# A change to a kernel

A Trainium2 kernel in Tile. Each change is traced through the code before it is run; then its result is given, and at the end why.

## The inputs

From the reference program:

~~~python
kernel_name = 'mk_gnn_resnorm_d1_gnn_r8_b32963'
def setup_inputs(seed: int=0):
    np.random.seed(seed)
    _w = jnp.asarray
    def _rec_inputs():
        import jax
        import jax.numpy as jnp
        _gk = jax.random.key(seed)
        x = -0.000202 + 1 * jax.random.normal(jax.random.fold_in(_gk, 1), (6250, 128), jnp.float32)
        src = jax.random.randint(jax.random.fold_in(_gk, 2), (100000,), 0, 6250, jnp.int32)
        dst = jax.random.randint(jax.random.fold_in(_gk, 3), (100000,), 0, 6250, jnp.int32)
        _o = jnp.argsort(dst, stable=True)
        src = src[_o]
        dst = dst[_o]
        edge_attr_4 = 0.000714719 + 1.00021 * jax.random.normal(jax.random.fold_in(_gk, 11), (100000, 4), jnp.float32)
        return (x, src, dst, edge_attr_4)
    x, src, dst, edge_attr_4 = _rec_inputs()
    def _L0_gnn_setup():
        import jax, jax.numpy as jnp
        import numpy as np
        N = 6250
        E = 100000
        H = 128
        ED = 4
        def layer_norm(x, g, b, eps=1e-05):
            mu = jnp.mean(x, axis=-1, keepdims=True)
            var = jnp.mean(jnp.square(x - mu), axis=-1, keepdims=True)
            return (x - mu) * jax.lax.rsqrt(var + eps) * g + b
        key = jax.random.key(seed)
        ks = jax.random.split(key, 12)
        def lin(k, fan_in, fan_out):
            bound = 1.0 / np.sqrt(fan_in)
            kw, kb = jax.random.split(k)
            W = jax.random.uniform(kw, (fan_in, fan_out), minval=-bound, maxval=bound, dtype=jnp.float32)
            b = jax.random.uniform(kb, (fan_out,), minval=-bound, maxval=bound, dtype=jnp.float32)
            return (W, b)
        node_features = jax.random.normal(ks[0], (N, H), dtype=jnp.float32)
        edge_index = jax.random.randint(ks[1], (2, E), 0, N, dtype=jnp.int32)
        edge_features = jax.random.normal(ks[2], (E, ED), dtype=jnp.float32)
        mW1, mb1 = lin(ks[3], 2 * H + ED, H)
        mW2, mb2 = lin(ks[4], H, H)
        uW1, ub1 = lin(ks[5], 2 * H, H)
        uW2, ub2 = lin(ks[6], H, H)
        ln_g = jnp.ones((H,), dtype=jnp.float32)
        ln_b = jnp.zeros((H,), dtype=jnp.float32)
        return {'node_features': node_features, 'edge_features': edge_features, 'mW1': mW1, 'mb1': mb1, 'mW2': mW2, 'mb2': mb2, 'uW1': uW1, 'ub1': ub1, 'uW2': uW2, 'ub2': ub2, 'ln_g': ln_g, 'ln_b': ln_b, 'edge_index': edge_index}
    _L0_gnn_all = _L0_gnn_setup()
    _L0_gnn_in = {k: v for k, v in _L0_gnn_all.items() if k in ('mW1', 'mb1', 'mW2', 'mb2', 'uW1', 'ub1', 'uW2', 'ub2', 'ln_g', 'ln_b')}
    del _L0_gnn_all
    return {'x': x, 'src': src, 'dst': dst, 'edge_attr_4': edge_attr_4, 'L0_gnn_mW1': _L0_gnn_in['mW1'], 'L0_gnn_mb1': _L0_gnn_in['mb1'], 'L0_gnn_mW2': _L0_gnn_in['mW2'], 'L0_gnn_mb2': _L0_gnn_in['mb2'], 'L0_gnn_uW1': _L0_gnn_in['uW1'], 'L0_gnn_ub1': _L0_gnn_in['ub1'], 'L0_gnn_uW2': _L0_gnn_in['uW2'], 'L0_gnn_ub2': _L0_gnn_in['ub2'], 'L0_gnn_ln_g': _L0_gnn_in['ln_g'], 'L0_gnn_ln_b': _L0_gnn_in['ln_b']}
~~~

## The kernel

This version passes the check below.

~~~python
from contextlib import ExitStack
import concourse.bass as bass
import concourse.tile as tile
from concourse import mybir
from concourse.masks import make_identity
from concourse._compat import with_exitstack
F32 = mybir.dt.float32
I32 = mybir.dt.int32
U8 = mybir.dt.uint8
AF = mybir.ActivationFunctionType
OP = mybir.AluOpType
AX = mybir.AxisListType
ENG = mybir.EngineType
PSUM = bass.MemoryType.PSUM
DRAM = bass.MemoryType.DRAM
P = 128
EPS = 1e-5
IN_RANGE = "indices of nodes, which the reference takes to be in range"
@with_exitstack
def kernel_body(
    ctx: ExitStack,
    tc: tile.TileContext,
    x: bass.AP,
    src: bass.AP,
    dst: bass.AP,
    edge_attr: bass.AP,
    mW1: bass.AP,
    mb1: bass.AP,
    mW2: bass.AP,
    mb2: bass.AP,
    uW1: bass.AP,
    ub1: bass.AP,
    uW2: bass.AP,
    ub2: bass.AP,
    ln_g: bass.AP,
    ln_b: bass.AP,
    out: bass.AP,
):
    nc = tc.nc
    N, H = x.shape
    E, ED = edge_attr.shape
    assert H == P and mW1.shape[0] == 2 * H + ED
    NT = -(-N // P)
    NP = NT * P
    G = 8
    GE = G * P
    NG = -(-E // GE)
    assert NG <= P
    W = 96
    NW = NP + W
    K1 = W + ED
    RB = 14
    AHEAD = 4
    LEAD = 2
    RAW = 5
    NQ = 4
    NM = 4
    BT = 4
    NC = 10
    EC = E // NC
    EQ = 80
    EJ = EC // EQ
    assert NG % RB == 0 and EC * NC == E and EJ * EQ == EC
    consts = ctx.enter_context(tc.tile_pool(name="consts", bufs=1))
    dram = ctx.enter_context(tc.tile_pool(name="dram", bufs=1, space=DRAM))
    fixed = ctx.enter_context(tc.tile_pool(name="fixed", bufs=1, space=PSUM))
    def groups(n, g):
        return [(i, min(g, n - i)) for i in range(0, n, g)]
    def bcast(name, row):
        t = consts.tile([P, H], F32, name=name)
        nc.sync.dma_start(t, row.rearrange("(o f) -> o f", o=1).to_broadcast([P, H]))
        return t
    batches = []
    for i0, n in groups(NT - 2, BT):
        batches.append((i0, n, (i0 + n) * P * E // (N * GE) + 1))
    batches.append((NT - 2, 2, NG))
    edges = ExitStack()
    edges.enter_context(tc.manual_schedule(engines={ENG.SP}))
    gath = edges.enter_context(tc.tile_pool(name="gath", bufs=AHEAD + 2))
    work = edges.enter_context(tc.tile_pool(name="edge", bufs=2))
    ps = edges.enter_context(tc.tile_pool(name="edge_ps", bufs=2, space=PSUM))
    def wide():
        return ps.tile([P, G, P], F32, name="pre")
    def narrow():
        return ps.tile([P, 2 * P], F32, name="pt")
    tables = ExitStack()
    tpool = tables.enter_context(tc.tile_pool(name="tables", bufs=1, side="right"))
    def by_group(a, pad):
        t = tpool.tile([P, GE], I32, name="list", bufs=2)
        full, rest = divmod(E, GE)
        low = full // 32 * 32
        if rest:
            nc.vector.memset(t[low:NG], pad)
        nc.sync.dma_start(t[:low], a[: low * GE].rearrange("(p j) -> p j", j=GE))
        for k in range(low, full):
            nc.sync.dma_start(t[k : k + 1], a[k * GE : (k + 1) * GE].rearrange("(o j) -> o j", o=1))
        if rest:
            nc.sync.dma_start(
                t[full : full + 1, :rest], a[full * GE :].rearrange("(o j) -> o j", o=1)
            )
        return t[:NG]
    def by_lane_now(g):
        t = consts.tile([P, G], I32, name=f"src{g}")
        nc.sync.dma_start(t, src[g * GE : (g + 1) * GE].rearrange("(i p) -> p i", p=P))
        return t
    src_0 = by_lane_now(0)
    x_sb = tpool.tile([P, NT, H], F32, name="x_sb")
    nf = N // P
    w1 = consts.tile([P, 2, H], F32, name="w1")
    src_l = by_group(src, 0)
    nc.scalar.dma_start(w1, mW1[: 2 * H].rearrange("(s k) f -> k s f", k=P))
    if N % P:
        nc.vector.memset(x_sb[:, nf, :], 0.0)
    for k, (i0, n) in enumerate(groups(nf, G)):
        eng = nc.sync if k % 2 else nc.scalar
        eng.dma_start(
            x_sb[:, i0 : i0 + n, :], x[i0 * P : (i0 + n) * P].rearrange("(i p) c -> p i c", p=P)
        )
    if N % P:
        nc.sync.dma_start(x_sb[: N - nf * P, nf, :], x[nf * P :])
    dst_l = by_group(dst, N)
    b1 = bcast("b1", mb1)
    mv = []
    for k in range(NM):
        t = consts.tile([K1, H], F32, name=f"mv{k}")
        nc.sync.dma_start(t[W:], mW1[2 * H :])
        mv.append(t)
    ident = consts.tile([P, P], F32, name="ident")
    make_identity(nc, ident)
    w_row_i = consts.tile([P, W], I32, name="w_row_i")
    nc.gpsimd.iota(w_row_i, pattern=[[1, W]], base=0, channel_multiplier=0)
    held_ps = fixed.tile([P, W + H], F32, name="held_ps")
    w_row, b_b = held_ps[:, :W], held_ps[:, W:]
    nc.vector.tensor_copy(w_row, w_row_i)
    p_col_i = consts.tile([P, 1], I32, name="p_col_i")
    nc.gpsimd.iota(p_col_i, pattern=[[0, 1]], base=0, channel_multiplier=1)
    p_col = consts.tile([P, 1], F32, name="p_col")
    nc.vector.tensor_copy(p_col, p_col_i)
    p_next = consts.tile([W, 1], F32, name="p_next")
    nc.vector.tensor_scalar(p_next, p_col[:W], 1.0, None, op0=OP.add)
    ones = consts.tile([P, P], F32, name="ones")
    nc.vector.memset(ones, 1.0)
    eps = consts.tile([P, 1], F32, name="eps")
    nc.vector.memset(eps, EPS)
    acc = consts.tile([P, NW], F32, name="acc")
    deg = consts.tile([1, NW], F32, name="deg")
    deg_g = consts.tile([W, NG], F32, name="deg_g")
    src_i = consts.tile([P, NG, G], I32, name="src_i")
    rel = consts.tile([P, NG, G], F32, name="rel")
    base_p = consts.tile([P, NG], F32, name="base_p")
    base_i = consts.tile([1, NG], I32, name="base_i")
    bad_i = consts.tile([1, 1], I32, name="bad_i")
    def by_lane(to, of):
        pt = wide()
        for i in range(G):
            nc.tensor.transpose(pt[:, i, :NG], of[:, i * P : (i + 1) * P], ident[:NG, :NG])
        nc.vector.tensor_copy(to.rearrange("c g i -> c i g"), pt[:, :, :NG])
    def to_row(col, n):
        pt = narrow()
        nc.tensor.transpose(pt[0:1, :n], col, ident[:n, :n])
        return pt[0:1, :n]
    src_n = work.tile([P, GE], F32, name="s")[:NG]
    nc.vector.tensor_copy(src_n, src_l)
    by_lane(src_i, src_n)
    def destination_lists():
        base_c = work.tile([NG, 1], F32, name="base_c", bufs=1)
        nc.vector.tensor_copy(base_c, dst_l[:, 0:1])
        rel_n = work.tile([P, GE], F32, name="s")[:NG]
        nc.vector.tensor_scalar(rel_n, dst_l, base_c, None, op0=OP.subtract)
        near_n = work.tile([P, GE], F32, name="s")[:NG]
        nc.vector.tensor_scalar(near_n, rel_n, float(W), -1.0, op0=OP.min, op1=OP.max)
        near_u = tpool.tile([NG, GE], U8, name="near_u")
        nc.vector.tensor_scalar(near_u, near_n, 1.0, None, op0=OP.add)
        nc.sync.dma_start(near_d[:, :], near_u)
        by_lane(rel, rel_n)
        base_f = work.tile([1, NG], F32, name="base_f", bufs=1)
        row = to_row(base_c, NG)
        nc.vector.tensor_copy(base_f, row)
        nc.vector.tensor_copy(base_i, row)
        p_b = narrow()
        nc.tensor.matmul(p_b[:, :NG], ones[0:1, :], base_f, start=True, stop=True)
        nc.vector.tensor_scalar(base_p, p_b[:, :NG], p_col, None, op0=OP.add)
        far = work.tile([NG, 2], F32, name="far", bufs=1)
        nc.vector.tensor_reduce(far[:, 0:1], rel_n, AX.X, OP.max)
        nc.vector.tensor_reduce(far[:, 1:2], rel_n, AX.X, OP.min)
        mid = (W - 1) / 2
        nc.vector.tensor_scalar(far, far, -mid, None, op0=OP.add)
        nc.vector.tensor_mul(far, far, far)
        nc.vector.tensor_reduce(far[:, 0:1], far, AX.X, OP.max)
        farthest = work.tile([1, 1], F32, name="farthest", bufs=1)
        nc.vector.tensor_reduce(farthest, to_row(far[:, 0:1], NG), AX.X, OP.max)
        bad = work.tile([1, 2], F32, name="bad", bufs=1)
        nc.vector.tensor_scalar(bad[:, 0:1], farthest, mid * mid, None, op0=OP.is_gt)
        below = work.tile([1, NG], F32, name="below", bufs=1)
        nc.vector.memset(below, 0.0)
        for i0, n, g in batches[:-1]:
            nc.vector.memset(below[:, g:], float((i0 + n) * P))
        nc.vector.tensor_sub(below, below, base_f)
        nc.vector.tensor_reduce(bad[:, 1:2], below, AX.X, OP.max)
        nc.vector.scalar_tensor_tensor(
            bad_i, bad[:, 1:2], 0.0, bad[:, 0:1], op0=OP.is_gt, op1=OP.max
        )
    tab_a = dram.tile([NP, H], F32, name="tab_a")
    tab_b = dram.tile([NW, H], F32, name="tab_b")
    ea_d = dram.tile([ED, NG * GE], F32, name="ea_d")
    near_d = dram.tile([NG, GE], U8, name="near_d")
    rows, bases, near = {}, {}, {}
    def fetch(g):
        if g >= NG:
            return
        rows[g] = gath.tile([P, G, H], F32, name="ga")
        for i in range(G):
            nc.gpsimd.indirect_dma_start(
                out=rows[g][:, i, :],
                out_offset=None,
                in_=x if g < RAW else tab_a[:, :],
                in_offset=bass.IndirectOffsetOnAxis(
                    ap=src_i[:, g, i : i + 1] if g else src_0[:, i : i + 1], axis=0
                ),
            )
    for g in range(RAW):
        fetch(g)
    turn = edges.enter_context(tc.tile_pool(name="turn", bufs=1))
    ea_l = {}
    def attributes(c):
        t = turn.tile([EQ, EJ * ED], F32, name="ea_l")
        chunk = edge_attr[c * EC : (c + 1) * EC]
        nc.sync.dma_start(t, chunk.rearrange("(q j) d -> q (j d)", q=EQ))
        ea_l[c] = t
    def attribute_rows(c):
        t = turn.tile([EQ, ED, EJ], F32, name="ea_t")
        nc.scalar.copy(t, ea_l.pop(c).rearrange("q (j d) -> q d j", d=ED))
        rows = ea_d[:, c * EC : (c + 1) * EC]
        nc.sync.dma_start(rows.rearrange("d (q j) -> q d j", q=EQ), t)
    def destinations(g):
        n = min(NQ, NG - g)
        t = work.tile([W, NQ, GE], U8, name="near")
        flat = near_d[g : g + n].rearrange("(o g) e -> o (g e)", o=1)
        nc.sync.dma_start(
            t[:, :n].rearrange("w g e -> w (g e)"), flat.to_broadcast([W, n * GE])
        )
        for k in range(n):
            near[g + k] = t[:, k, :]
    xT = consts.tile([P, NP], F32, name="xT")
    def by_node(t):
        return t[:NP].rearrange("(i p) f -> p i f", p=P)
    zeros = tpool.tile([W, H], F32, name="zeros")
    nc.vector.memset(zeros, 0.0)
    nc.sync.dma_start(tab_b[NP:NW], zeros)
    def product(i0, n, part):
        pm = wide()
        for i in range(n):
            cols = slice((i0 + i) * P, (i0 + i + 1) * P)
            nc.tensor.matmul(pm[:, i, :], xT[:, cols], w1[:, part, :], start=True, stop=True)
        return pm[:, :n]
    attributes(0)
    for k, (i0, n) in enumerate(groups(NT, G)):
        pt = wide()
        for i in range(n):
            nc.tensor.transpose(pt[:, i, :], x_sb[:, i0 + i, :], ident)
        nc.scalar.copy(xT[:, i0 * P : (i0 + n) * P], pt[:, :n, :].rearrange("p i f -> p (i f)"))
        pm = product(i0, n, 1)
        tb = tpool.tile([P, G, H], F32, name="t", bufs=2)
        nc.vector.tensor_add(tb[:, :n], pm, b1[:, None, :].to_broadcast([P, n, H]))
        nc.sync.dma_start(by_node(tab_b)[:, i0 : i0 + n, :], tb[:, :n])
        if k == 2:
            destination_lists()
            destinations(0)
    attribute_rows(0)
    for i0, n in groups(NT, G):
        pm = product(i0, n, 0)
        ta = tpool.tile([P, G, H], F32, name="t", bufs=2)
        nc.scalar.copy(ta[:, :n], pm)
        nc.sync.dma_start(by_node(tab_a)[:, i0 : i0 + n, :], ta[:, :n])
        cols = slice(i0 * P, NW if i0 + n == NT else (i0 + n) * P)
        nc.vector.memset(acc[:, cols], 0.0)
        nc.vector.memset(deg[:, cols], 0.0)
    if E < NG * GE:
        pad = tpool.tile([ED, NG * GE - E], F32, name="pad")
        nc.vector.memset(pad, 0.0)
        nc.sync.dma_start(ea_d[:, E:], pad)
    tables.close()
    w2u = consts.tile([P, H], F32, name="w2u")
    mb2u = consts.tile([1, H], F32, name="mb2u")
    u1x = consts.tile([P, H], F32, name="u1x")
    u2 = consts.tile([P, H], F32, name="u2")
    ub1_col = consts.tile([P, 1], F32, name="ub1_col")
    ub2_row = consts.tile([1, BT, H], F32, name="ub2_row")
    g_b = consts.tile([P, H], F32, name="g_b")
    raw_w = {}
    def load_weights():
        for name, shape in (("w2", [P, H]), ("u1a", [P, H]), ("mb2", [P, 1]), ("b", [P, H])):
            raw_w[name] = work.tile(shape, F32, name=f"raw_{name}", bufs=1)
        nc.sync.dma_start(raw_w["w2"], mW2)
        nc.sync.dma_start(raw_w["u1a"], uW1[P:])
        nc.sync.dma_start(raw_w["mb2"], mb2.rearrange("(f o) -> f o", o=1))
        nc.sync.dma_start(u1x, uW1[:P])
        nc.sync.dma_start(u2, uW2)
        nc.sync.dma_start(ub1_col, ub1.rearrange("(f o) -> f o", o=1))
        nc.sync.dma_start(
            ub2_row, ub2.rearrange("(o i f) -> o i f", o=1, i=1).to_broadcast([1, BT, H])
        )
        for t, row in ((g_b, ln_g), (raw_w["b"], ln_b)):
            nc.sync.dma_start(t, row.rearrange("(o f) -> o f", o=1).to_broadcast([P, H]))
    def fuse_weights():
        nc.scalar.copy(b_b, raw_w["b"])
        pt = narrow()
        nc.tensor.transpose(pt[:, :P], raw_w["w2"], ident)
        w2T = work.tile([P, P], F32, name="w2T", bufs=1)
        nc.scalar.copy(w2T, pt[:, :P])
        pm = narrow()
        nc.tensor.matmul(pm[:, :H], w2T, raw_w["u1a"], start=True, stop=True)
        nc.tensor.matmul(pm[0:1, H:], raw_w["mb2"], raw_w["u1a"], start=True, stop=True)
        nc.scalar.copy(w2u, pm[:, :H])
        nc.scalar.copy(mb2u, pm[0:1, H:])
    def node_batch(i0, n, work, ps):
        cols = slice(i0 * P, (i0 + n) * P)
        m = (min((i0 + n) * P, N) - i0 * P) // n
        assert m * n == min((i0 + n) * P, N) - i0 * P
        def rows_of(t):
            return t[i0 * P : i0 * P + m * n].rearrange("(p j) f -> p j f", j=n)
        def flat(t):
            return t[:, :n].rearrange("p i f -> p (i f)")
        def moments(v):
            mv = work.tile([P, BT, 2], F32, name="mv")
            for i in range(n):
                st = work.tile([P, 6], F32, name="st")
                nc.vector.bn_stats(st, v[:, i, :])
                nc.vector.bn_aggr(mv[:, i, :], st)
            return mv
        def std(mv):
            r = work.tile([P, BT], F32, name="r")
            nc.scalar.activation(r[:, :n], mv[:, :n, 1], AF.Sqrt, bias=eps)
            return r
        xs = work.tile([P, BT, H], F32, name="xs")
        if m < P:
            nc.vector.memset(xs[m // 32 * 32 :, :n], 0.0)
        nc.sync.dma_start(xs[:m, :n], rows_of(x))
        acc_b = work.tile([P, BT, P], F32, name="acc_b")
        nc.scalar.copy(flat(acc_b), acc[:, cols])
        deg_b = work.tile([1, BT, P], F32, name="deg_b")
        nc.scalar.copy(flat(deg_b), deg[:, cols])
        yield
        y = ps.tile([P, BT, H], F32, name="y")
        nc.tensor.matmul(flat(y), u1x, xT[:, cols], start=True, stop=False)
        nc.tensor.matmul(flat(y), w2u, flat(acc_b), start=False, stop=False)
        nc.tensor.matmul(flat(y), mb2u, flat(deg_b), start=False, stop=True)
        yield
        uT = work.tile([P, BT, P], F32, name="uT")
        nc.scalar.activation(flat(uT), flat(y), AF.Silu, bias=ub1_col)
        nc.tensor.matmul(flat(y), ones[0:1, :], flat(ub2_row), start=True, stop=False)
        by_p = flat(uT).rearrange("k (p j) -> k p j", j=n)
        for i in range(n):
            nc.tensor.matmul(y[:, i, :], by_p[:, :, i], u2, start=False, stop=i == n - 1)
        yield
        nc.vector.tensor_add(y[:, :n], y[:, :n], xs[:, :n])
        mv = moments(y)
        nc.vector.tensor_add(xs[:, :n], xs[:, :n], b_b[:, None, :].to_broadcast([P, n, H]))
        yield
        r = std(mv)
        yield
        nc.vector.reciprocal(r[:, :n], r[:, :n])
        z = work.tile([P, BT, H], F32, name="z")
        for i in range(n):
            nc.vector.scalar_tensor_tensor(
                y[:, i, :], y[:, i, :], mv[:, i, 0:1], g_b, op0=OP.subtract, op1=OP.mult
            )
            nc.vector.scalar_tensor_tensor(
                z[:, i, :], y[:, i, :], r[:, i : i + 1], xs[:, i, :], op0=OP.mult, op1=OP.add
            )
        mz = moments(z)
        yield
        rz = std(mz)
        yield
        nc.vector.reciprocal(rz[:, :n], rz[:, :n])
        shift = work.tile([P, BT], F32, name="shift")
        nc.vector.scalar_tensor_tensor(
            shift[:, :n], mz[:, :n, 0], -1.0, rz[:, :n], op0=OP.mult, op1=OP.mult
        )
        o = work.tile([P, BT, H], F32, name="o")
        for i in range(n):
            nc.scalar.activation(
                o[:, i, :], z[:, i, :], AF.Identity, bias=shift[:, i : i + 1], scale=rz[:, i : i + 1]
            )
        yield
        nc.sync.dma_start(rows_of(out), o[:m, :n])
    def advance(running):
        for b in list(running):
            if next(b, running) is running:
                running.remove(b)
    held = edges.enter_context(tc.tile_pool(name="held", bufs=1))
    NH = 3
    hbuf = []
    for k in range(NH):
        hbuf.append(held.tile([P, G, H], F32, name=f"h{k}"))
    NST = 3
    nodes = edges.enter_context(tc.tile_pool(name="nodes", bufs=1))
    node_ps = edges.enter_context(tc.tile_pool(name="node_ps", bufs=1, space=PSUM))
    stbuf = [held.tile([K1, GE], F32, name=f"st{k}") for k in range(NST)]
    def load_bases(g):
        _, vals = nc.values_load_multi_w_load_instructions(
            base_i[0:1, g : g + RB],
            engines=(ENG.SP, ENG.DVE),
            min_val=0,
            max_val=NP,
            skip_runtime_bounds_check_because=IN_RANGE,
        )
        for k, v in enumerate(vals):
            bases[g + k] = v
    def load(g):
        if g % NQ == 0 and g:
            destinations(g)
        if g % RB == 0:
            load_bases(g)
        nc.sync.dma_start(mv[g % NM][:W], tab_b[bass.ds(bases[g], W), :])
        nc.sync.dma_start(stbuf[g % NST][W:], ea_d[:, g * GE : (g + 1) * GE])
    def matrices(g):
        nc.vector.tensor_scalar(
            stbuf[g % NST][:W],
            near.pop(g),
            p_next,
            0.0,
            op0=OP.is_equal,
            op1=OP.add,
            accum_out=deg_g[:, g : g + 1],
        )
        oh = work.tile([P, G, W], F32, name="oh")
        nc.vector.tensor_tensor(
            oh,
            w_row[:, None, :].to_broadcast([P, G, W]),
            rel[:, g, :, None].to_broadcast([P, G, W]),
            op=OP.is_equal,
        )
        return oh
    def hidden(g):
        h = hbuf[g % NH]
        ga = rows.pop(g)
        raw = g < RAW
        if raw:
            px = wide()
            for i in range(G):
                nc.tensor.transpose(px[:, i, :], ga[:, i, :], ident)
            xg = work.tile([P, G, P], F32, name="s")
            nc.vector.tensor_copy(xg, px)
        pre = wide()
        st = stbuf[g % NST].rearrange("k (i c) -> k i c", i=G)
        for i in range(G):
            nc.tensor.matmul(pre[:, i, :], st[:, i, :], mv[g % NM], start=True, stop=not raw)
            if raw:
                nc.tensor.matmul(pre[:, i, :], xg[:, i, :], w1[:, 0, :], start=False, stop=True)
        if raw:
            nc.scalar.activation(h, pre, AF.Silu)
            return h
        s = work.tile([P, G, H], F32, name="s")
        nc.vector.tensor_add(s, ga, pre)
        nc.scalar.activation(h, s, AF.Silu)
        return h
    def by_nodes(g, h, oh):
        pt = narrow()
        nc.tensor.transpose(pt[0:1, P : P + W], deg_g[:, g : g + 1], ident[:W, :W])
        for i in range(G):
            nc.tensor.matmul(pt[:, :W], h[:, i, :], oh[:, i, :], start=i == 0, stop=i == G - 1)
        return pt
    def add(g, pt):
        for to, of in ((acc, pt[:, :W]), (deg, pt[0:1, P : P + W])):
            at = to[:, bass.ds(bases[g], W)]
            nc.vector.tensor_add(at, at, of)
    for g in range(LEAD):
        load(g)
    oh, h, pt, running = {0: matrices(0)}, {}, {}, []
    for g in range(NG + 2):
        if g == 3:
            load_weights()
        if g == 5:
            fuse_weights()
        for c in range(1, NC):
            if g == max(1, c * EC // GE - 8):
                attributes(c)
            if g == max(1, c * EC // GE - 8) + 1:
                attribute_rows(c)
        if g + AHEAD >= RAW:
            fetch(g + AHEAD)
        if g + LEAD < NG:
            load(g + LEAD)
        if g + 1 < NG:
            oh[g + 1] = matrices(g + 1)
        if g < NG:
            h[g] = hidden(g)
        if 0 <= g - 1 < NG:
            pt[g - 1] = by_nodes(g - 1, h.pop(g - 1), oh.pop(g - 1))
        if g - 2 >= 0:
            add(g - 2, pt.pop(g - 2))
        for i0, n, first in batches:
            if g - 1 == first:
                running.append(node_batch(i0, n, nodes, node_ps))
        advance(running)
    while running:
        advance(running)
    edges.close()
    def all_nodes():
        with tc.tile_pool(name="nodes_g", bufs=2) as nodes:
            with tc.tile_pool(name="nodes_g_ps", bufs=1, space=PSUM) as node_ps:
                for i0, n, _ in batches:
                    running = [node_batch(i0, n, nodes, node_ps)]
                    while running:
                        advance(running)
    bad = nc.values_load(bad_i[0:1, 0:1], min_val=0, max_val=1,
                         skip_runtime_bounds_check_because="the result of a comparison")
    with tc.If(bad > 0):
        general(tc, tab_a, tab_b, src_i, rel, base_p, ea_d, p_col, ident, mW1, acc, deg)
        all_nodes()
def general(tc, tab_a, tab_b, src_i, rel, base_p, ea_d, p_col, ident, mW1, acc, deg):
    nc = tc.nc
    NP, H = tab_a.shape
    _, NG, G = src_i.shape
    ED = ea_d.shape[0]
    GE = G * P
    WR = 144
    SPARE = NP
    NA = NP + P
    with ExitStack() as es:
        dram = es.enter_context(tc.tile_pool(name="g_dram", bufs=1, space=DRAM))
        keep = es.enter_context(tc.tile_pool(name="g_keep", bufs=1))
        ps = es.enter_context(tc.tile_pool(name="g_ps", bufs=1, space=PSUM))
        sums = dram.tile([NA, WR], F32, name="sums")
        zeros = keep.tile([P, WR], F32, name="zeros")
        nc.vector.memset(zeros, 0.0)
        for i in range(NA // P):
            nc.sync.dma_start(sums[i * P : (i + 1) * P], zeros)
        below = keep.tile([P, P], F32, name="below")
        col_i = keep.tile([P, P], I32, name="col_i")
        nc.gpsimd.iota(col_i, pattern=[[1, P]], base=0, channel_multiplier=-1)
        nc.vector.tensor_scalar(below, col_i, 0.0, None, op0=OP.is_lt)
        spare = keep.tile([P, 1], F32, name="spare")
        nc.vector.tensor_scalar(spare, p_col, float(SPARE), None, op0=OP.add)
        we = keep.tile([ED, H], F32, name="we")
        nc.sync.dma_start(we, mW1[2 * H :])
        dst_f = keep.tile([P, NG, G], F32, name="dst_f")
        base_b = keep.tile([P, NG], F32, name="base_b")
        nc.vector.tensor_scalar(base_b, base_p, p_col, None, op0=OP.subtract)
        nc.vector.tensor_tensor(
            dst_f, rel, base_b[:, :, None].to_broadcast([P, NG, G]), op=OP.add
        )
        h = keep.tile([P, G, WR], F32, name="h")
        nc.vector.memset(h[:, :, H:], 0.0)
        nc.vector.memset(h[:, :, H : H + 1], 1.0)
        with tc.For_i(0, NG, 1) as g:
            src_g = keep.tile([P, G], I32, name="src_g")
            nc.vector.tensor_copy(src_g, src_i[:, bass.ds(g, 1), :].rearrange("p g i -> p (g i)"))
            dst_g = keep.tile([P, G], F32, name="dst_g")
            nc.vector.tensor_copy(dst_g, dst_f[:, bass.ds(g, 1), :].rearrange("p g i -> p (g i)"))
            dst_gi = keep.tile([P, G], I32, name="dst_gi")
            nc.vector.tensor_copy(dst_gi, dst_g)
            ea_g = keep.tile([ED, GE], F32, name="ea_g")
            nc.sync.dma_start(ea_g, ea_d[:, bass.ds(g * GE, GE)])
            ga = keep.tile([P, G, H], F32, name="ga")
            gb = keep.tile([P, G, H], F32, name="gb")
            for i in range(G):
                for t, tab, idx in ((ga, tab_a, src_g), (gb, tab_b, dst_gi)):
                    nc.gpsimd.indirect_dma_start(
                        out=t[:, i, :],
                        out_offset=None,
                        in_=tab[:, :],
                        in_offset=bass.IndirectOffsetOnAxis(ap=idx[:, i : i + 1], axis=0),
                    )
            pre = ps.tile([P, G, H], F32, name="pre")
            for i in range(G):
                nc.tensor.matmul(
                    pre[:, i, :], ea_g[:, i * P : (i + 1) * P], we, start=True, stop=True
                )
            s = keep.tile([P, G, H], F32, name="s")
            nc.vector.tensor_add(s, ga, gb)
            nc.vector.tensor_add(s, s, pre)
            nc.scalar.activation(h[:, :, :H], s, AF.Silu)
            for i in range(G):
                d = dst_g[:, i : i + 1]
                pd = ps.tile([P, P], F32, name="pd")
                nc.tensor.transpose(pd, d.to_broadcast([P, P]), ident)
                same = keep.tile([P, P], F32, name="same")
                nc.vector.tensor_tensor(same, pd, d.to_broadcast([P, P]), op=OP.is_equal)
                before = keep.tile([P, P], F32, name="before")
                nc.vector.tensor_mul(before, same, below)
                n_before = keep.tile([P, 1], F32, name="n_before")
                nc.vector.tensor_reduce(n_before, before, AX.X, OP.add)
                shift = keep.tile([P, 1], F32, name="shift")
                nc.vector.tensor_tensor(shift, spare, d, op=OP.subtract)
                nc.vector.scalar_tensor_tensor(
                    shift, n_before, 0.0, shift, op0=OP.is_gt, op1=OP.mult
                )
                row = keep.tile([P, 1], I32, name="row")
                nc.vector.tensor_add(row, shift, d)
                ph = ps.tile([P, WR], F32, name="ph")
                nc.tensor.matmul(ph, same, h[:, i, :], start=True, stop=True)
                hs = keep.tile([P, WR], F32, name="hs")
                nc.vector.tensor_copy(hs, ph)
                nc.gpsimd.indirect_dma_start(
                    out=sums[:, :],
                    out_offset=bass.IndirectOffsetOnAxis(ap=row, axis=0),
                    in_=hs,
                    in_offset=None,
                    compute_op=OP.add,
                )
        for i in range(NP // P):
            part = keep.tile([P, WR], F32, name="part")
            nc.sync.dma_start(part, sums[i * P : (i + 1) * P])
            p_s = ps.tile([P, P], F32, name="p_s")
            nc.tensor.transpose(p_s, part[:, :H], ident)
            nc.vector.tensor_copy(acc[:, i * P : (i + 1) * P], p_s)
            p_d = ps.tile([1, P], F32, name="p_d")
            nc.tensor.transpose(p_d, part[:, H : H + 1], ident)
            nc.vector.tensor_copy(deg[:, i * P : (i + 1) * P], p_d)
_INS = [
    "x", "src", "dst", "edge_attr_4",
    "L0_gnn_mW1", "L0_gnn_mb1", "L0_gnn_mW2", "L0_gnn_mb2",
    "L0_gnn_uW1", "L0_gnn_ub1", "L0_gnn_uW2", "L0_gnn_ub2",
    "L0_gnn_ln_g", "L0_gnn_ln_b",
]
_OUTS = [((6250, 128), "float32")]
def kernel(**inputs):
    import numpy as _np
    import concourse.bacc as _bacc
    import concourse.tile as _tile
    from concourse import mybir as _mybir
    from concourse.bass_utils import run_bass_kernel_spmd as _run
    nc = _bacc.Bacc("TRN2", target_bir_lowering=False, num_devices=1)
    arrays, args = {}, []
    for name in _INS:
        a = _np.ascontiguousarray(inputs[name])
        arrays[f"in_{name}_dram"] = a
        args.append(nc.dram_tensor(f"in_{name}_dram", a.shape, _mybir.dt.from_np(a.dtype), kind="ExternalInput").ap())
    for i, (shape, dtype) in enumerate(_OUTS):
        dt = _mybir.dt.from_np(_np.dtype(dtype))
        args.append(nc.dram_tensor(f"out_{i}_dram", shape, dt, kind="ExternalOutput").ap())
    with _tile.TileContext(nc) as tc:
        kernel_body(tc, *args)
    r = _run(nc, [arrays], core_ids=[0])
    got = tuple(r.results[0][f"out_{i}_dram"] for i in range(len(_OUTS)))
    return got[0]
~~~

## The check

Each version is built for the chip and then run in the instruction-level simulator with its race detector on. The run must end, and the outputs must be finite and agree with the reference within bounds. A version can fail by a data race, a semaphore race, a deadlock, NaN or inf, wrong values, a read of memory that it has not written, or a refusal by the build. The simulator fills memory that was never written with NaN and refuses most reads of bytes that still belong to an earlier tile. Tile gives a tile its slot at its first write; tiles of one tag take their slots in the order in which the code first writes them, while other ready work may be reordered; a deadlock over slots is found when the kernel is built. The race detector takes semaphore waits and drains, with what follows from them, as order. Queue order serves between TensorE's matmuls and transposes, except in the row-tile case below; on another engine it does not order a compute instruction's write after an earlier compute instruction's read, whatever the distance. It also counts as data races, when nothing orders them, two engines on one PSUM bank and 32-partition quadrant, reads included; two matmuls from different row tiles of one tiling mode into one bank and quadrant; and two Pool instructions in which different Q7 cores both read or both write the same 16 partitions, the cores being counted from each operand's start partition. A wait on an engine's compute instruction covers its earlier compute instructions. Most reads of SBUF or PSUM bytes last written under another tensor's name are refused, padding included.

## Change 1, to the kernel above

~~~diff
--- before.py
+++ after.py
@@ -51,10 +51,11 @@
     K1 = W + ED
     RB = 14
     AHEAD = 4
-    LEAD = 2
+    LEAD = 4
     RAW = 5
+    MADE = 3
     NQ = 4
-    NM = 4
+    NM = 5
     BT = 4
     NC = 10
     EC = E // NC
@@ -75,14 +76,14 @@
         batches.append((i0, n, (i0 + n) * P * E // (N * GE) + 1))
     batches.append((NT - 2, 2, NG))
     edges = ExitStack()
-    edges.enter_context(tc.manual_schedule(engines={ENG.SP}))
+    edges.enter_context(tc.manual_schedule(engines={ENG.SP, ENG.PE, ENG.DVE, ENG.Activation}))
     gath = edges.enter_context(tc.tile_pool(name="gath", bufs=AHEAD + 2))
     work = edges.enter_context(tc.tile_pool(name="edge", bufs=2))
     ps = edges.enter_context(tc.tile_pool(name="edge_ps", bufs=2, space=PSUM))
     def wide():
-        return ps.tile([P, G, P], F32, name="pre")
+        return ps.tile([P, G, P], F32, name="pre", bufs=3)
     def narrow():
-        return ps.tile([P, 2 * P], F32, name="pt")
+        return wide()[:, :2, :].rearrange("p i f -> p (i f)")
     tables = ExitStack()
     tpool = tables.enter_context(tc.tile_pool(name="tables", bufs=1, side="right"))
     def by_group(a, pad):
@@ -129,8 +130,8 @@
     make_identity(nc, ident)
     w_row_i = consts.tile([P, W], I32, name="w_row_i")
     nc.gpsimd.iota(w_row_i, pattern=[[1, W]], base=0, channel_multiplier=0)
-    held_ps = fixed.tile([P, W + H], F32, name="held_ps")
-    w_row, b_b = held_ps[:, :W], held_ps[:, W:]
+    held_ps = fixed.tile([P, 5 * W], F32, name="held_ps")
+    w_row = held_ps[:, 4 * W :]
     nc.vector.tensor_copy(w_row, w_row_i)
     p_col_i = consts.tile([P, 1], I32, name="p_col_i")
     nc.gpsimd.iota(p_col_i, pattern=[[0, 1]], base=0, channel_multiplier=1)
@@ -253,21 +254,23 @@
             cols = slice((i0 + i) * P, (i0 + i + 1) * P)
             nc.tensor.matmul(pm[:, i, :], xT[:, cols], w1[:, part, :], start=True, stop=True)
         return pm[:, :n]
-    attributes(0)
-    for k, (i0, n) in enumerate(groups(NT, G)):
+    def turn_x(i0, n):
         pt = wide()
         for i in range(n):
             nc.tensor.transpose(pt[:, i, :], x_sb[:, i0 + i, :], ident)
         nc.scalar.copy(xT[:, i0 * P : (i0 + n) * P], pt[:, :n, :].rearrange("p i f -> p (i f)"))
+    attributes(0)
+    parts = groups(NT, G)
+    turn_x(*parts[0])
+    for k, (i0, n) in enumerate(parts):
+        if k + 1 < len(parts):
+            turn_x(*parts[k + 1])
         pm = product(i0, n, 1)
         tb = tpool.tile([P, G, H], F32, name="t", bufs=2)
         nc.vector.tensor_add(tb[:, :n], pm, b1[:, None, :].to_broadcast([P, n, H]))
         nc.sync.dma_start(by_node(tab_b)[:, i0 : i0 + n, :], tb[:, :n])
-        if k == 2:
-            destination_lists()
-            destinations(0)
-    attribute_rows(0)
-    for i0, n in groups(NT, G):
+    destination_lists()
+    for k, (i0, n) in enumerate(parts):
         pm = product(i0, n, 0)
         ta = tpool.tile([P, G, H], F32, name="t", bufs=2)
         nc.scalar.copy(ta[:, :n], pm)
@@ -275,6 +278,9 @@
         cols = slice(i0 * P, NW if i0 + n == NT else (i0 + n) * P)
         nc.vector.memset(acc[:, cols], 0.0)
         nc.vector.memset(deg[:, cols], 0.0)
+        if k == 2:
+            destinations(0)
+            attribute_rows(0)
     if E < NG * GE:
         pad = tpool.tile([ED, NG * GE - E], F32, name="pad")
         nc.vector.memset(pad, 0.0)
@@ -285,11 +291,12 @@
     u1x = consts.tile([P, H], F32, name="u1x")
     u2 = consts.tile([P, H], F32, name="u2")
     ub1_col = consts.tile([P, 1], F32, name="ub1_col")
-    ub2_row = consts.tile([1, BT, H], F32, name="ub2_row")
+    ub2_row = consts.tile([1, H], F32, name="ub2_row")
     g_b = consts.tile([P, H], F32, name="g_b")
+    b_b = consts.tile([P, H], F32, name="b_b")
     raw_w = {}
     def load_weights():
-        for name, shape in (("w2", [P, H]), ("u1a", [P, H]), ("mb2", [P, 1]), ("b", [P, H])):
+        for name, shape in (("w2", [P, H]), ("u1a", [P, H]), ("mb2", [P, 1])):
             raw_w[name] = work.tile(shape, F32, name=f"raw_{name}", bufs=1)
         nc.sync.dma_start(raw_w["w2"], mW2)
         nc.sync.dma_start(raw_w["u1a"], uW1[P:])
@@ -297,13 +304,10 @@
         nc.sync.dma_start(u1x, uW1[:P])
         nc.sync.dma_start(u2, uW2)
         nc.sync.dma_start(ub1_col, ub1.rearrange("(f o) -> f o", o=1))
-        nc.sync.dma_start(
-            ub2_row, ub2.rearrange("(o i f) -> o i f", o=1, i=1).to_broadcast([1, BT, H])
-        )
-        for t, row in ((g_b, ln_g), (raw_w["b"], ln_b)):
+        nc.sync.dma_start(ub2_row, ub2.rearrange("(o f) -> o f", o=1))
+        for t, row in ((g_b, ln_g), (b_b, ln_b)):
             nc.sync.dma_start(t, row.rearrange("(o f) -> o f", o=1).to_broadcast([P, H]))
     def fuse_weights():
-        nc.scalar.copy(b_b, raw_w["b"])
         pt = narrow()
         nc.tensor.transpose(pt[:, :P], raw_w["w2"], ident)
         w2T = work.tile([P, P], F32, name="w2T", bufs=1)
@@ -348,7 +352,14 @@
         yield
         uT = work.tile([P, BT, P], F32, name="uT")
         nc.scalar.activation(flat(uT), flat(y), AF.Silu, bias=ub1_col)
-        nc.tensor.matmul(flat(y), ones[0:1, :], flat(ub2_row), start=True, stop=False)
+        yield
+        nc.tensor.matmul(
+            y[:, :n],
+            ones[0:1, :],
+            ub2_row[:, None, :].to_broadcast([1, n, H]),
+            start=True,
+            stop=False,
+        )
         by_p = flat(uT).rearrange("k (p j) -> k p j", j=n)
         for i in range(n):
             nc.tensor.matmul(y[:, i, :], by_p[:, :, i], u2, start=False, stop=i == n - 1)
@@ -377,7 +388,8 @@
         nc.vector.scalar_tensor_tensor(
             shift[:, :n], mz[:, :n, 0], -1.0, rz[:, :n], op0=OP.mult, op1=OP.mult
         )
-        o = work.tile([P, BT, H], F32, name="o")
+        yield
+        o = z
         for i in range(n):
             nc.scalar.activation(
                 o[:, i, :], z[:, i, :], AF.Identity, bias=shift[:, i : i + 1], scale=rz[:, i : i + 1]
@@ -393,7 +405,7 @@
     hbuf = []
     for k in range(NH):
         hbuf.append(held.tile([P, G, H], F32, name=f"h{k}"))
-    NST = 3
+    NST = 5
     nodes = edges.enter_context(tc.tile_pool(name="nodes", bufs=1))
     node_ps = edges.enter_context(tc.tile_pool(name="node_ps", bufs=1, space=PSUM))
     stbuf = [held.tile([K1, GE], F32, name=f"st{k}") for k in range(NST)]
@@ -414,7 +426,7 @@
             load_bases(g)
         nc.sync.dma_start(mv[g % NM][:W], tab_b[bass.ds(bases[g], W), :])
         nc.sync.dma_start(stbuf[g % NST][W:], ea_d[:, g * GE : (g + 1) * GE])
-    def matrices(g):
+    def node_matrix(g):
         nc.vector.tensor_scalar(
             stbuf[g % NST][:W],
             near.pop(g),
@@ -424,7 +436,8 @@
             op1=OP.add,
             accum_out=deg_g[:, g : g + 1],
         )
-        oh = work.tile([P, G, W], F32, name="oh")
+    def edge_matrix(g):
+        oh = work.tile([P, G, W], F32, name="oh", bufs=3)
         nc.vector.tensor_tensor(
             oh,
             w_row[:, None, :].to_broadcast([P, G, W]),
@@ -432,60 +445,67 @@
             op=OP.is_equal,
         )
         return oh
+    def products(g, xg=None):
+        pre = wide()
+        st = stbuf[g % NST].rearrange("k (i c) -> k i c", i=G)
+        for i in range(G):
+            nc.tensor.matmul(pre[:, i, :], st[:, i, :], mv[g % NM], start=True, stop=xg is None)
+            if xg is not None:
+                nc.tensor.matmul(pre[:, i, :], xg[:, i, :], w1[:, 0, :], start=False, stop=True)
+        return pre
     def hidden(g):
         h = hbuf[g % NH]
         ga = rows.pop(g)
-        raw = g < RAW
-        if raw:
+        if g < RAW:
             px = wide()
             for i in range(G):
                 nc.tensor.transpose(px[:, i, :], ga[:, i, :], ident)
             xg = work.tile([P, G, P], F32, name="s")
             nc.vector.tensor_copy(xg, px)
-        pre = wide()
-        st = stbuf[g % NST].rearrange("k (i c) -> k i c", i=G)
-        for i in range(G):
-            nc.tensor.matmul(pre[:, i, :], st[:, i, :], mv[g % NM], start=True, stop=not raw)
-            if raw:
-                nc.tensor.matmul(pre[:, i, :], xg[:, i, :], w1[:, 0, :], start=False, stop=True)
-        if raw:
-            nc.scalar.activation(h, pre, AF.Silu)
-            return h
-        s = work.tile([P, G, H], F32, name="s")
-        nc.vector.tensor_add(s, ga, pre)
-        nc.scalar.activation(h, s, AF.Silu)
+            nc.scalar.activation(h, products(g, xg), AF.Silu)
+        else:
+            s = work.tile([P, G, H], F32, name="s")
+            nc.vector.tensor_add(s, ga, pre.pop(g))
+            nc.scalar.activation(h, s, AF.Silu)
         return h
     def by_nodes(g, h, oh):
-        pt = narrow()
-        nc.tensor.transpose(pt[0:1, P : P + W], deg_g[:, g : g + 1], ident[:W, :W])
+        pt = held_ps[:, g % 2 * 2 * W : (g % 2 + 1) * 2 * W]
+        nc.tensor.transpose(pt[0:1, W:], deg_g[:, g : g + 1], ident[:W, :W])
         for i in range(G):
             nc.tensor.matmul(pt[:, :W], h[:, i, :], oh[:, i, :], start=i == 0, stop=i == G - 1)
         return pt
     def add(g, pt):
-        for to, of in ((acc, pt[:, :W]), (deg, pt[0:1, P : P + W])):
+        for to, of in ((acc, pt[:, :W]), (deg, pt[0:1, W:])):
             at = to[:, bass.ds(bases[g], W)]
             nc.vector.tensor_add(at, at, of)
     for g in range(LEAD):
         load(g)
-    oh, h, pt, running = {0: matrices(0)}, {}, {}, []
+    for g in range(MADE):
+        node_matrix(g)
+    pre, oh, h, pt, running = {}, {0: edge_matrix(0)}, {}, {}, []
     for g in range(NG + 2):
         if g == 3:
             load_weights()
         if g == 5:
             fuse_weights()
         for c in range(1, NC):
-            if g == max(1, c * EC // GE - 8):
+            if g == max(1, c * EC // GE - 10):
                 attributes(c)
-            if g == max(1, c * EC // GE - 8) + 1:
+            if g == max(1, c * EC // GE - 10) + 1:
                 attribute_rows(c)
         if g + AHEAD >= RAW:
             fetch(g + AHEAD)
         if g + LEAD < NG:
             load(g + LEAD)
-        if g + 1 < NG:
-            oh[g + 1] = matrices(g + 1)
+        if g + MADE < NG:
+            node_matrix(g + MADE)
+        if g >= RAW:
+            for k in range(g if g == RAW else g + MADE - 1, min(g + MADE, NG)):
+                pre[k] = products(k)
         if g < NG:
             h[g] = hidden(g)
+        if g + 1 < NG:
+            oh[g + 1] = edge_matrix(g + 1)
         if 0 <= g - 1 < NG:
             pt[g - 1] = by_nodes(g - 1, h.pop(g - 1), oh.pop(g - 1))
         if g - 2 >= 0:
~~~

### Trace

1. The diff, hunk by hunk.
 - Constants: `LEAD` 2→4, `MADE = 3` new, `NM` 4→5 (`mv`).
 - `manual_schedule` now also holds PE, DVE and Activation. PSUM tag `pre` gets `bufs=3`; `narrow()` becomes a view of a `pre` tile, and tag `pt` goes.
 - `held_ps` becomes [P, 480], with `w_row` in columns 384:480 and `b_b` moved out.
 - Table phase: `turn_x` runs one part ahead; `destination_lists`, `destinations(0)` and `attribute_rows(0)` come later.
 - Weights: `ub2_row` [1, H], `b_b` in `consts`, `raw_b` gone.
 - `node_batch`: a yield after Silu, a broadcast bias matmul, a yield after `shift`, and `o = z`.
 - `NST` 3→5; `matrices` is split into `node_matrix` and `edge_matrix` (`oh` bufs=3); `products` runs ahead; `by_nodes` writes `held_ps`; attributes load two groups earlier.

2. PSUM banks. `held_ps` is 1920 B, one bank. `pre` is 4096 B, two banks, times 3 = 6. `y` is one bank. That is 8 of 8, so it fits.

3. SBUF. `consts` comes to about 92.9 KB: `acc` and `deg` 25472 each, `xT` 25088, `src_i` and `rel` 3136 each, the rest small. `gath` 24576, `edge` about 28100, `turn` about 4000, `held` 3×4096 + 5×4096 = 32768, `nodes` about 10400. The total is near 193 KB. With `tables` (about 44.4 KB) in place of `held` and `nodes` it is near 194 KB. The usable space is about 208 KiB, well above both.

4. Does `pre` run out of slots now that PE follows code order? In the table phase `turn_x(k+1)` and `product(k)` are each read before the third tile after them is written. For g < 5, `px` and the product are both consumed inside `hidden`. At g=5 `fuse_weights` takes two tiles and copies them out, then `products(5)`, `(6)` and `(7)` fill three slots. `hidden(5)` reads the first before `products(8)` at g=6. Afterwards g, g+1 and g+2 are live at most, and nothing else takes the tag. It closes.

5. Rings. At trip g, `load(g+4)` writes `stbuf[(g+4)%5]` and `mv[(g+4)%5]`, last used by group g-1, whose `products` stand in an earlier trip. At g=0 `load(4)` writes `stbuf[4]`, which is fresh; at g=1 `load(5)` reuses buffer 0 after `hidden(0)`. `near` has two slots of four groups: `destinations(8)` at g=4 needs the tile of groups 0..3, last read by `node_matrix(3)` at g=0. `ga(6)` at g=2 needs `hidden(0)`, already issued. `oh` has three slots and two live tiles. All close.

6. Does `by_nodes` destroy other data in the `held_ps` bank? Columns are 0:192 for even g and 192:384 for odd g; `w_row` lies above both. The Trainium skill (PSUM page) states that a first matmul clears written-bits over the bank and quadrants but leaves the data. The deg transpose is finished before the eight-matmul group, and no other group is open there. `w_row` and the previous `pt` keep their values. DVE reads against PE writes are within one tensor, and Tile serializes same-bank pairs of two engines. No race follows.

7. Operands. The bias matmul writes `y[:, :n]`, n×128 ≤ 512 columns, from a step-0 broadcast moving operand of matching shape. `o = z` makes the activation elementwise in place, with `rz` and `shift` separate tiles. `b_b` is loaded by the DMA at g=3, before the first node batch at g=10, and `all_nodes` still finds it in `consts`.

8. `node_batch` now has ten yields, hence eleven segments: 1 loads `xs`, 2 first matmuls, 3 Silu, 4 second matmuls, 5 adds with `xs`, 6 std, 7 `z` (last read of `xs`), 8 rz, 9 shift, 10 activation, 11 store. The pool `nodes` has `bufs=1`. Do overlapping batches block each other? Batch 0: first = 4·128·100000 // (6250·1024) + 1 = 9, so it starts at g=10; the next starts at g=18. At g=18 the old one is in segment 9, with `xs`, `acc_b`, `y` and `uT` all past their last reads. The new `z` comes at g=24, after the store at g=20. Middle batches close.

9. The last ones. `groups(47, 4)` ends with (40,4) and (44,3). For (40,4), first = 89, start g=90; for (44,3), first = 94+1 = 95, start g=96; (47,2) has first = `NG` = 98, start g=99, inside `range(100)`. At g=96 batch (40,4) runs segment 7 ahead of segment 1 of (44,3), because `running` is in start order; `xs` is just free. That pair closes.

10. At g=99 batch (44,3) has reached segment 4 (96:1, 97:2, 98:3, 99:4). Its `xs` is still to be read by `nc.vector.tensor_add(y[:, :n], y[:, :n], xs[:, :n])` in segment 5 and by `z` in segment 7. In the same `advance`, (47,2) runs segment 1. There m = (6250 − 6016)/2 = 117 < 128, so `nc.vector.memset(xs[m // 32 * 32 :, :n], 0.0)` is the first write of the new `xs`. It needs the only `xs` slot.

11. The slot is released only after all accessors of the old `xs`. Those remaining are DVE instructions emitted in `while running: advance(running)`, after the memset. DVE is now in `manual_schedule(engines={... ENG.DVE ...})`, so its code order is kept: the memset stands in front of the DVE reads that would free its slot. Formerly only SP was held, and DVE could take segments 5 to 7 of (44,3) first; the SP load of `xs` did not stand before anything that release needed. That escape is gone.

12. Weighing. PSUM sharing, rings and space hold. The cycle at g=99 does not depend on timing: new `xs` memset → release of old `xs` → later DVE reads → memset. No other fault was found ahead of it. The forecast is a slot deadlock found when the kernel is built.

Verdict before the run: it deadlocks (chance of passing: 4 in 100).

### Result

The version deadlocked.

~~~text
DeadlockException: Deadlock detected!
Tile xs_6840 (needed by I-6841, InstMemset from kernel.py::341) is waiting for a slot of tag 'xs' (without tag= or offset=, a tile's tag is its name) of pool 'nodes' (bufs=1); all of that tag's slots are held by xs_6788.
Tile y_6860 (needed by I-6861, InstMatmult from kernel.py::349) is waiting for a slot of tag 'y' (without tag= or offset=, a tile's tag is its name) of pool 'node_ps' (bufs=1); all of that tag's slots are held by y_6810.
If the tiles on a line above must be live at the same time, raise bufs= for their tag or give some of them another tag.
  line 654, in kernel: with _tile.TileContext(nc) as tc:
~~~

## Trying a fix

Steps 10 and 11 found this: `xs_6840` is the last batch's tile, its memset I-6841 stuck behind `xs_6788` of (44,3); `y_6860` likewise waits for `y_6810`. The repair must put (44,3)'s remaining DVE and Activation work ahead of the last batch; draining first needs no SBUF.

~~~diff
--- before.py
+++ after.py
@@ -513,4 +513,6 @@
         for i0, n, first in batches:
             if g - 1 == first:
+                while first == NG and running:
+                    advance(running)
                 running.append(node_batch(i0, n, nodes, node_ps))
         advance(running)
~~~

At g=99 every segment of (40,4) and (44,3) is now emitted before (47,2) begins, so `xs`, `y`, and also `mv` and `r`, which would have closed the same cycle in segments 5 and 6, come free without later code. The last `add(97)` still stands ahead of the batch. No space is added. Earlier pairs are eight or six segments apart and unchanged. The remaining risk is a race or value fault that the deadlock hid. Chance of passing: 86 in 100.

The patched version passed the check.

The pass confirms that the drain cures the fault: the remaining work of (44,3) now stands ahead of the last batch's first write. The patched version was not run on a chip. It gives up the overlap of the last two batches, but none of the held engines or the work run ahead. Second slots for `xs`, `mv` and `r` would be another place to mend, so "must" in the try is too strong. That `mv` and `r` would have blocked is read from the code; no run showed it alone.

## Why change 1 failed

Rule, from the check: a tile gets its slot at its first write. With `bufs=1` that write waits for all accessors of the old tile, and an engine in `manual_schedule` follows code order. The `y` wait is a follower: the old `y` is read by the same stalled DVE work.

The unchanged kernel had the same single slots, but only `ENG.SP` was held, so DVE could run the older reads first.

On a chip. The build stops while the instructions are being ordered, so no program exists and nothing reaches a chip.

The trace in hindsight. The forecast of a slot deadlock was right, and steps 10 and 11 decided it. The batch starts, the ten yields and m = 117 recount correctly. Step 5 is false in "`oh` has three slots and two live tiles": `edge_matrix(g + 1)` stands before `by_nodes(g - 1, ...)`, so three are live (g−1, g, g+1). They just fit, and the slot reused is that of g−2. Step 10 followed only `xs`; the `y` wait in the message was not foreseen, nor were the `mv` and `r` waits that the code shows at the same spacing. The patched version keeps the PSUM sharing of step 6, and its pass bears that step out for the check.

To carry over. When an engine is moved into `manual_schedule`, take each tag of overlapping generators at their smallest spacing, here `bufs=1` and the last pair, and the old tile whose slot the new one reuses. Check that the first write of the new tile does not stand on that engine before a remaining access of the old tile, or before work of that engine which such an access needs, by way of other engines too. A first write that merely stands earlier in the code than a remaining access on another engine, as that of `y` does, closes no cycle by itself.
